# A change to a kernel

A Trainium2 kernel in Tile. Each change is traced through the code before it is run; then its result is given, and at the end why.

## The inputs

From the reference program:

~~~python
kernel_name = 'mk_metaformer_d2_conv_nchw96_1d9c43'
~~~

The reference program's inputs, by name, type and shape:

~~~text
x: float32 [2, 96, 96, 96]
L0_conv_in_proj_w: float32 [384, 96]
L0_conv_off1_w: float32 [192, 192, 3, 3]
L0_conv_off1_b: float32 [192]
L0_conv_bn_gamma: float32 [192]
L0_conv_bn_beta: float32 [192]
L0_conv_bn_mean: float32 [192]
L0_conv_bn_var: float32 [192]
L0_conv_off2_w: float32 [2, 192, 1, 1]
L0_conv_x_proj_weight: float32 [4, 38, 192]
L0_conv_dt_projs_weight: float32 [4, 192, 6]
L0_conv_dt_projs_bias: float32 [4, 192]
L0_conv_A_logs: float32 [768, 16]
L0_conv_Ds: float32 [768]
L0_conv_ln_gamma: float32 [192]
L0_conv_ln_beta: float32 [192]
L0_conv_out_proj_w: float32 [96, 192]
L0_ffn_W1: float32 [384, 96]
L0_ffn_b1: float32 [384]
L0_ffn_W2: float32 [96, 384]
L0_ffn_b2: float32 [96]
L1_conv_kv_w: float32 [192, 96]
L1_conv_q_w: float32 [96, 96]
L1_conv_lepe_w: float32 [96, 1, 5, 5]
L1_conv_lepe_b: float32 [96]
L1_conv_proj_w: float32 [96, 96]
L1_conv_proj_b: float32 [96]
L1_ffn_W1: float32 [384, 96]
L1_ffn_b1: float32 [384]
L1_ffn_W2: float32 [96, 384]
L1_ffn_b2: float32 [96]
~~~

## The kernel

This version passes the check below. Parts that the changes do not touch are left out, as marked.

~~~python
from contextlib import ExitStack
import concourse.bass as bass
import concourse.tile as tile
from concourse import mybir
from concourse.masks import make_identity
from concourse._compat import with_exitstack
F32 = mybir.dt.float32
HP = mybir.dt.float16
BF = mybir.dt.bfloat16
F8 = mybir.dt.float8e5
AF = mybir.ActivationFunctionType
ALU = mybir.AluOpType
AX = mybir.AxisListType
PSUM = bass.MemoryType.PSUM
DRAM = bass.MemoryType.DRAM
NB = 2
C = 96
HW = 96
NTOK = HW * HW
WIN = 6
NW = HW // WIN
SEQ = WIN * WIN
T = WIN * HW
# ... lines 24 to 31 stand in the diff
HD = 32
CELLS = HW // 2
NCELL = CELLS * CELLS
EPS_LNC = 1e-6
# ... lines 36 to 65 stand in the diff
            nc.tensor.matmul(
# ... lines 67 to 77 stand in the diff
            nc.tensor.matmul(
                py[:C, c, :H2],
                w.w2[:, m, :],
                h8[:, m, c * H2 : (c + 1) * H2],
                start=(m == 0),
                stop=(m == NM - 1),
# ... lines 84 to 91 stand in the diff
    def quantized(src, shape, name, keep8):
        f = tmp.tile(shape, F32, tag=name, name=pre + name)
        nc.sync.dma_start(f, src)
        q = (const if keep8 else tmp).tile(shape, F8, tag=pre + name + "q", name=pre + name + "q")
        nc.vector.tensor_copy(q, f, saturate=False)
        if keep8:
            return q
        g = const.tile(shape, F32, tag=pre + name + "g", name=pre + name + "g")
        nc.vector.tensor_copy(g, q)
        return g
    w.w1 = quantized(W1t, [C, HID], "w1", True)
    w.w2 = quantized(W2t, [128, NM, C], "w2", True)
# ... lines 104 to 110 stand in the diff
        nc.sync.dma_start(t, a[name])
        return t
    k.w_in = load("in_proj", [C, 4 * C])
    k.w_c1 = load("off1", [C, 2, 9, 2 * C])
    k.w_out = load("out_proj", [C, 2, C])
    k.dt_b = load("dt_b", [C, KG, 2])
    k.ln_g = load("ln_g", [C, 2])
    k.ln_b = load("ln_b", [C, 2])
    bnv = tmp.tile([C, 5, 2], F32, tag="bnv", name="bnv")
    nc.sync.dma_start(bnv, a["bn"])
    k.bn_s = cp.tile([C, 2], F32, tag="bn_s", name="bn_s")
    k.bn_t = cp.tile([C, 2], F32, tag="bn_t", name="bn_t")
    nc.scalar.activation(k.bn_s, bnv[:, 4, :], AF.Sqrt, bias=k.eps5[:C])
    nc.vector.reciprocal(k.bn_s, k.bn_s)
    nc.vector.tensor_tensor(k.bn_s, k.bn_s, bnv[:, 1, :], ALU.mult)
    nc.vector.tensor_tensor(k.bn_t, bnv[:, 0, :], bnv[:, 3, :], ALU.subtract)
    nc.vector.tensor_tensor(k.bn_t, k.bn_t, k.bn_s, ALU.mult)
    nc.vector.tensor_tensor(k.bn_t, k.bn_t, bnv[:, 2, :], ALU.add)
    off2 = tmp.tile([C, 4], F32, tag="off2", name="off2")
    nc.sync.dma_start(off2, a["off2"])
    k.w_off = cp.tile([C, 4, C], F32, tag="w_off", name="w_off")
    nc.vector.tensor_copy(k.w_off, off2.unsqueeze(2).to_broadcast([C, 4, C]))
    xp = tmp.tile([C, 2, KG, 6 + 2 * NS], F32, tag="xp", name="xp")
    nc.sync.dma_start(xp, a["x_proj"])
    k.w_dl = cp.tile([C, 2, 2, C], F32, tag="w_dl", name="w_dl")
# ... lines 136 to 189 stand in the diff
            nc.tensor.matmul(
                pi[:C, c, : 4 * HW],
                k.w_in[:, half * C : (half + 1) * C],
                xn[:, 4 * c : 4 * c + 4, :],
# ... lines 194 to 204 stand in the diff
        for c in range(2):
            nc.tensor.matmul(
                pz[:C, c, :H2],
                k.w_in[:, (2 + half) * C : (3 + half) * C],
                xn[:, 1 + 3 * c : 4 + 3 * c, :],
# ... lines 210 to 221 stand in the diff
        for ih in range(2):
            for tap in range(9):
                dy, dx = tap // 3, tap % 3
                for c in range(2):
                    nc.tensor.matmul(
                        pc[:C, c, :H2],
                        k.w_c1[:, ih, tap, oh * C : (oh + 1) * C],
                        xin[:, ih, 3 * c + dy : 3 * c + dy + 3, dx : dx + HW],
                        start=(n == 0),
# ... lines 231 to 244 stand in the diff
            for c in range(2):
                nc.tensor.matmul(
                    po[:C, c, :H2],
                    k.w_off[:, 2 * half + yx, :],
                    t[:, half, c * H2 : (c + 1) * H2],
# ... lines 250 to 302 stand in the diff
                    nc.tensor.matmul(
                        pt[:C, c, :H2],
                        k.w_dt[:, kg, half * C : (half + 1) * C],
                        xd[:, c, :],
# ... lines 307 to 408 stand in the diff
                )
            else:
                for c in range(2):
                    rows = yv[:, c].rearrange("p (w i j) -> p w i j", i=WIN, j=WIN)
                    nc.vector.tensor_tensor(
                        rows,
                        rows,
# ... lines 416 to 513 stand in the diff
        pool = lambda name, bufs, **kw: at.enter_context(tc.tile_pool(name=name, bufs=bufs, **kw))
        big = pool("att", 1)
        wk = pool("attw", 3)
        ps = pool("ps_s", 2, space=PSUM)
        pa = pool("ps_a", 2, space=PSUM)
# ... lines 519 to 521 left out
        for n0 in range(0, nblk, 12):
            pv = ps.tile([128, 3, 512], F32, tag="s", name="pv")
            for n in range(12):
                nc.tensor.matmul(
                    pv[:, n // 4, (n % 4) * C : (n % 4 + 1) * C],
                    xn[:, (n0 + n) * 128 : (n0 + n + 1) * 128],
# ... lines 528 to 537 left out
        for n0 in range(0, NTOK, 1536):
            pk = ps.tile([128, 3, 512], F32, tag="s", name="pk")
            for i in range(3):
                nc.tensor.matmul(
                    pk[:C, i, :], W.k, xn[:, n0 + i * 512 : n0 + (i + 1) * 512], start=True, stop=True
                )
            nc.scalar.copy(kH[:, n0 : n0 + 1536], pk[:C].rearrange("p i n -> p (i n)"))
# ... lines 545 to 560 left out
        for m in range(NCELL // 128):
            m18 = wk.tile([128, HEADS, NTOK // 512], F32, tag="m18", name="m18")
            for g in range(NTOK // 512):
                pm = ps.tile([128, 3, 512], F32, tag="s", name="pm")
                for hd in range(HEADS):
                    hs = slice(hd * HD, (hd + 1) * HD)
# ... lines 567 to 577 left out
        pt = pa.tile([128, 512], F32, tag="a", name="pt")
# ... lines 579 to 593 left out
        for mc in range(6):
# ... lines 595 to 597 left out
            for n in range(nblk):
# ... lines 599 to 607 left out
                for hd in range(HEADS):
                    hs = slice(hd * HD, (hd + 1) * HD)
# ... lines 610 to 626 left out
            for hd, row, lo, hi, i in parts:
# ... lines 628 to 630 left out
                pb = ps.tile([128, 3, 512], F32, tag="s", name="pb")
# ... lines 632 to 640 left out
                r0 = 1 + 8 * mc + lo // CELLS
# ... lines 642 to 647 left out
def _l1_rows(k, P, W, ffn, xn, xs, dist, x2, out, q):
    nc = k.nc
    R = 2 * WIN
    i0 = q * WIN
    rows = xn.rearrange("p (i r w) -> p i r w", r=2, w=HW)[:, i0 : i0 + WIN]
# ... lines 653 to 675 left out
    nc.scalar.activation(p9, p9, AF.Exp, scale=C**-0.5)
# ... lines 677 to 683 left out
    for g in range(4):
        lo, hi = max(y0 + 4 * g, 0), min(y0 + 4 * g + 4, HW)
# ... lines 686 to 695 left out
    for t in range(25):
        di, dj = t // 5, t % 5
        src = vch[:, di : di + R, dj : dj + HW]
# ... lines 699 to 705 left out
    for r in range(2):
        for t in range(9):
            di, dj = t // 3, t % 3
            pb = P.ps.tile(k.pshape, F32, tag="p", name="pb2")
            for i in range(WIN):
                nc.tensor.matmul(
                    pb[:C, i // 3, (i % 3) * HW : (i % 3 + 1) * HW],
                    p9[:, r * WIN + i, t : t + 1].to_broadcast([HW, C]),
                    k.ident[:HW, :HW],
# ... lines 715 to 717 left out
            ft = P.wk.tile([C, WIN, HW], F32, tag="ft", name="ft", bufs=3)
            for c in range(2):
                a0 = i0 + di + 3 * c
                nc.vector.tensor_tensor(
                    ft[:, 3 * c : 3 * c + 3].rearrange("p i (w s) -> p i w s", s=2),
                    pb[:C, c, :H2].rearrange("p (i w s) -> p i w s", i=3, s=2),
                    dist[:, a0 : a0 + 3, dj : dj + CELLS]
                    .unsqueeze(3)
                    .to_broadcast([C, 3, CELLS, 2]),
                    ALU.mult,
                )
            nc.gpsimd.tensor_tensor(accr[:, :, r], accr[:, :, r], ft, ALU.add)
    xr = P.wk.tile([C, 2 * T], F32, tag="xr", name="xr", bufs=2)
    nc.sync.dma_start(xr, x2[:, q * 2 * T : (q + 1) * 2 * T])
    af = acc.rearrange("p r w -> p (r w)")
    for c2 in range(2):
        pp = P.ps.tile(k.pshape, F32, tag="p", name="pp2")
        for c in range(2):
            n0 = c2 * T + c * H2
            nc.tensor.matmul(pp[:C, c, :H2], W.p, af[:, n0 : n0 + H2], start=True, stop=True)
        x3 = P.wk.tile([C, T], F32, tag="x3", name="x3", bufs=2)
        nc.vector.scalar_tensor_tensor(
            x3.rearrange("p (c n) -> p c n", c=2),
            pp[:C, :, :H2],
            W.pb,
            xr[:, c2 * T : (c2 + 1) * T].rearrange("p (c n) -> p c n", c=2),
            ALU.add,
# ... lines 745 to 751 stand in the diff
    nc = k.nc
    with ExitStack() as st:
        pool = lambda name, bufs, **kw: st.enter_context(tc.tile_pool(name=name, bufs=bufs, **kw))
        cp = pool("l1c", 1)
        W = Ctx()
        def load(name, shape):
            t = cp.tile(shape, F32, tag=name, name=name)
# ... lines 759 to 762 left out
        W.pb, W.lb, W.lw = load("proj_b", [C, 1]), load("lepe_b", [C, 1]), load("lepe_w", [C, 25])
        with tc.tile_pool(name="l1t", bufs=1) as tmp:
            ffn = _ffn_weights(k, cp, tmp, "f1", a["W1_1"], a["b1_1"], a["W2_1"], a["b2_1"])
        img = pool("img", 1)
        for b in range(NB):
            xn = img.tile([C, NTOK], F32, tag="xn", name="xn")
            xs = img.tile([C, CELLS + 2, CELLS + 2], F32, tag="xs", name="xs")
            dist = img.tile([C, CELLS + 2, CELLS + 2], F32, tag="dist", name="dist")
            nc.gpsimd.memset(xs, 0.0)
            nc.gpsimd.memset(dist, 0.0)
            with ExitStack() as ns:
                npool = ns.enter_context(tc.tile_pool(name="nrm", bufs=2))
                nps = ns.enter_context(tc.tile_pool(name="ps_n", bufs=3, space=PSUM))
                k.pshape = [128, 2, 512]
                for s in range(NW):
                    xt = npool.tile([C, 2, H2], F32, tag="xt", name="xt1")
                    nc.sync.dma_start(
# ... lines 780 to 786 stand in the diff
                    cells = xs[:, 1 + 3 * s : 4 + 3 * s, 1 : CELLS + 1]
                    nc.vector.tensor_tensor(cells, hs[:, 0:6:2], hs[:, 1:6:2], ALU.add)
                    nc.vector.tensor_scalar(cells, cells, 0.25, None, ALU.mult)
            _l1_attention(k, tc, W, xn, xs, dist)
            with ExitStack() as rs:
                P = Ctx()
                P.wk = rs.enter_context(tc.tile_pool(name="rw", bufs=1))
                P.ps = rs.enter_context(tc.tile_pool(name="ps_r", bufs=3, space=PSUM))
                P.p1 = rs.enter_context(tc.tile_pool(name="ps_l", bufs=2, space=PSUM))
                for q in range(CELLS // WIN):
                    _l1_rows(k, P, W, ffn, xn, xs, dist, x2d[b], out[b], q)
@with_exitstack
def tile_metaformer(ctx: ExitStack, tc: tile.TileContext, a, out):
# ... lines 800 to 805 stand in the diff
    def filled(name, shape, v):
        t = const.tile(shape, F32, tag=name, name=name)
        nc.gpsimd.memset(t, v)
        return t
    k.mean96 = filled("mean96", [C, C], 1.0 / C)
    k.mean192 = filled("mean192", [C, C], 1.0 / (2 * C))
    k.ones = filled("ones", [128, 32], 1.0)
    k.onesb = const.tile([128, 128], BF, tag="onesb", name="onesb")
# ... lines 814 to 819 stand in the diff
    _layer1(k, tc, a, x2d, out)
def _laid_out(i):
    import numpy as np
    by2 = lambda v: v.reshape(2, C).T
    l0, l1 = "L0_conv_", "L1_conv_"
    kv = i[l1 + "kv_w"].reshape(HEADS, 2, HD, C).transpose(3, 1, 0, 2).reshape(C, 2, C)
    a = {
        "x": i["x"],
        "in_proj": i[l0 + "in_proj_w"].T,
# ... lines 829 to 833 left out
        "x_proj": i[l0 + "x_proj_weight"].reshape(KG, 6 + 2 * NS, 2, C).transpose(3, 2, 0, 1),
        "dt_w": i[l0 + "dt_projs_weight"].transpose(0, 2, 1),
        "dt_b": i[l0 + "dt_projs_bias"].reshape(KG, 2, C).transpose(2, 0, 1),
        "A_logs": i[l0 + "A_logs"]
        .reshape(KG, 2, 8, NG, NS)
        .transpose(4, 2, 0, 1, 3)
        .reshape(128, KG * 2 * NG),
        "Ds": i[l0 + "Ds"].reshape(KG, 2, C).transpose(2, 0, 1),
        "ln_g": by2(i[l0 + "ln_gamma"]),
        "ln_b": by2(i[l0 + "ln_beta"]),
        "out_proj": i[l0 + "out_proj_w"].T.reshape(2, C, C).transpose(1, 0, 2),
        "k_w": kv[:, 0],
        "v_w": kv[:, 1],
        "q_w": i[l1 + "q_w"].T,
# ... lines 848 to 875 left out
~~~

## The check

Each version is built for the chip and then run in the instruction-level simulator with its race detector on. The run must end, and the outputs must be finite and agree with the reference within bounds. A version can fail by a data race, a semaphore race, a deadlock, NaN or inf, wrong values, a read of memory that it has not written, or a refusal by the build. The simulator fills memory that was never written with NaN and refuses most reads of bytes that still belong to an earlier tile. Tile gives a tile its slot at its first write; tiles of one tag take their slots in the order in which the code first writes them, while other ready work may be reordered; a deadlock over slots is found when the kernel is built.

## Change 1, to the kernel above

~~~diff
--- before.py
+++ after.py
@@ -24,8 +24,11 @@
 H2 = T // 2
 NS = 16
 KG = 4
+NQ = 4
+CB = 32
+NBL = C // CB
+PAST = 1e33
 NG = 12
-U = 3
 HID = 384
 NM = HID // 128
 HEADS = 3
@@ -36,30 +39,40 @@
 EPS = 1e-5
 class Ctx:
     pass
-def _ln(k, pool, psum, ptag, x, eps, out, pre):
+def _all(steps):
+    for _ in steps:
+        pass
+def _ln(k, pool, psum, ptag, x, eps, out, pre, tags=None, bufs=None):
     nc = k.nc
     n = x.shape[2]
+    t0, t1 = tags or (pre + "xc", pre + "sq")
     mu = psum.tile(k.pshape, F32, tag=ptag, name=pre + "mu")
     for c in range(2):
         nc.tensor.matmul(mu[:C, c, :n], k.mean96, x[:, c, :], start=True, stop=True)
-    xc = pool.tile([C, 2, n], F32, tag=pre + "xc", name=pre + "xc")
+    yield
+    xc = pool.tile([C, 2, n], F32, tag=t0, name=pre + "xc", bufs=bufs)
     nc.vector.tensor_tensor(xc, x, mu[:C, :2, :n], ALU.subtract)
-    sq = pool.tile([C, 2, n], F32, tag=pre + "sq", name=pre + "sq")
+    sq = pool.tile([C, 2, n], F32, tag=t1, name=pre + "sq", bufs=bufs)
     nc.scalar.activation(sq, xc, AF.Square)
+    yield
     va = psum.tile(k.pshape, F32, tag=ptag, name=pre + "va")
     for c in range(2):
         nc.tensor.matmul(va[:C, c, :n], k.mean96, sq[:, c, :], start=True, stop=True)
-    rs = pool.tile([C, 2, n], F32, tag=pre + "sq", name=pre + "rs")
-    nc.scalar.activation(rs, va[:C, :2, :n], AF.Sqrt, bias=eps[:C])
-    nc.vector.reciprocal(rs, rs)
+    yield
+    rs = sq
+    nc.scalar.activation(rs, va[:C, :2, :n], AF.Ln, bias=eps[:C])
+    nc.scalar.activation(rs, rs, AF.Exp, scale=-0.5)
+    yield
     kw = {"saturate": False} if out.dtype == F8 else {}
     nc.vector.tensor_tensor(out, xc, rs, ALU.mult, **kw)
-def _ffn(k, pool, psum, ptag, w, x1, out):
+    yield
+def _ffn(k, pool, psum, ptag, w, x1, out, tags=None, bufs=None):
     nc = k.nc
     x1v = x1.rearrange("p (c n) -> p c n", c=2)
     xq = pool.tile([C, 2, H2], F8, tag="fxq", name="fxq")
-    _ln(k, pool, psum, ptag, x1v, k.eps5, xq, "f")
+    yield from _ln(k, pool, psum, ptag, x1v, k.eps5, xq, "f", tags, bufs)
     h16 = pool.tile([128, NM, T], HP, tag="fh16", name="fh16")
+    h8 = pool.tile([128, NM, T], F8, tag="fh8", name="fh8")
     for m in range(NM):
         ph = psum.tile(k.pshape, F32, tag=ptag, name="fph")
         for c in range(2):
@@ -67,11 +80,12 @@
                 ph[:, c, :H2], w.w1[:, m * 128 : (m + 1) * 128], xq[:, c, :], start=True, stop=True
             )
         nc.scalar.copy(h16[:, m, :].rearrange("p (c n) -> p c n", c=2), ph[:, :2, :H2])
+        yield
         nc.vector.tensor_scalar(
             h16[:, m, :], h16[:, m, :], w.b1[:, m : m + 1], 0.0, ALU.add, ALU.max
         )
-    h8 = pool.tile([128, NM, T], F8, tag="fh8", name="fh8")
     nc.vector.tensor_copy(h8, h16, saturate=False)
+    yield
     py = psum.tile(k.pshape, F32, tag=ptag, name="fpy")
     for c in range(2):
         for m in range(NM):
@@ -84,8 +98,10 @@
             )
     y16 = pool.tile([C, T], HP, tag="fy16", name="fy16")
     nc.scalar.copy(y16.rearrange("p (c n) -> p c n", c=2), py[:C, :2, :H2])
+    yield
     nc.vector.tensor_scalar(y16, y16, w.b2, None, ALU.add)
     nc.vector.tensor_tensor(out, x1, y16, ALU.add)
+    yield
 def _ffn_weights(k, const, tmp, pre, W1t, b1t, W2t, b2t):
     nc = k.nc
     w = Ctx()
@@ -104,7 +120,7 @@
     w.b1 = quantized(b1t, [128, NM], "b1", False)
     w.b2 = quantized(b2t, [C, 1], "b2", False)
     return w
-def _l0_weights(k, a, cp, tmp):
+def _l0_weights(k, a, cp, tmp, ps, dram):
     nc = k.nc
     def load(name, shape):
         t = cp.tile(shape, F32, tag=name, name=name)
@@ -136,54 +152,86 @@
     nc.vector.memset(k.w_dl, 0.0)
     k.w_dt = cp.tile([C, KG, 2 * C], F32, tag="w_dt", name="w_dt")
     nc.vector.memset(k.w_dt, 0.0)
+    k.w_bc = cp.tile([C, 2, 2, 3, 2, NS], F32, tag="w_bc", name="w_bc")
     for kg in range(KG):
-        o, row = kg % 2, kg // 2 * 6
-        nc.vector.tensor_copy(k.w_dl[:, :, o, row : row + 6], xp[:, :, kg, 0:6])
-        nc.sync.dma_start(k.w_dt[row : row + 6, kg, :], a["dt_w"][kg])
-    k.w_bc = cp.tile([C, 2, KG, 2, 128], F32, tag="w_bc", name="w_bc")
-    for half in range(2):
-        for kg in range(KG):
-            nc.vector.tensor_copy(
-                k.w_bc[:, half, kg].rearrange("p b (n d) -> p b n d", n=NS),
-                xp[:, half, kg, 6:]
-                .rearrange("p (b n) -> p b n", b=2)
-                .unsqueeze(3)
-                .to_broadcast([C, 2, NS, 8]),
-            )
-    k.A = cp.tile([128, KG * 2 * NG], F32, tag="A", name="A")
-    nc.sync.dma_start(k.A, a["A_logs"])
-    nc.scalar.activation(k.A, k.A, AF.Exp)
-    nc.vector.tensor_scalar(k.A, k.A, -1.0, None, ALU.mult)
+        o, kk = kg % 2, kg // 2
+        nc.vector.tensor_copy(k.w_dl[:, :, o, kk * 6 : kk * 6 + 6], xp[:, :, kg, 0:6])
+        nc.sync.dma_start(k.w_dt[kk * 6 : kk * 6 + 6, kg, :], a["dt_w"][kg])
+        for j in range(3):
+            src = xp[:, :, kg, 6 : 6 + NS] if j < 2 else xp[:, :, kg, 6 + NS :]
+            nc.vector.tensor_copy(k.w_bc[:, :, o, j, kk, :], src)
+    k.selb = cp.tile([2 * CB, 2, NQ, 128], F32, tag="selb", name="selb")
+    for j in range(2):
+        rows = slice(CB * j, CB * j + CB)
+        for kk in range(2):
+            c0 = CB * j + NS * kk
+            for i in range(NQ):
+                nc.vector.tensor_copy(
+                    k.selb[rows, kk, i].rearrange("p (q c) -> p q c", c=CB),
+                    k.ident[rows, c0 + i : c0 + NS : NQ].unsqueeze(2).to_broadcast([CB, NQ, CB]),
+                )
+    k.fold = cp.tile([128, CB], F32, tag="fold", name="fold")
+    nc.vector.tensor_reduce(
+        k.fold, k.ident.rearrange("p (q c) -> p c q", c=CB), AX.X, ALU.add
+    )
+    ad = dram.tile([NS, KG * 2, C], F32, tag="ad", name="ad")
+    src = a["A_logs"].rearrange("(n d) (k g) -> n d k g", n=NS, g=NG)
+    for n in range(NS):
+        nc.sync.dma_start(ad[n].rearrange("k (d g) -> d k g", g=NG), src[n])
+    na = KG * 2 * NBL
+    at = tmp.tile([NQ * na, 128], F32, tag="at", name="at")
+    rows = ad.rearrange("(q i) k (b c) -> i (k b) q c", i=NQ, c=CB)
+    for i in range(NQ):
+        nc.sync.dma_start(
+            at[i * na : (i + 1) * na, :].rearrange("p (q c) -> p q c", c=CB), rows[i]
+        )
+    pa = ps.tile([128, 128], F32, tag="pa", name="pa")
+    nc.tensor.transpose(pa[:, : NQ * na], at, k.ident[: NQ * na, : NQ * na])
+    k.A = cp.tile([128, NQ, KG, 2, NBL], F32, tag="A", name="A")
+    Af = k.A.rearrange("p i k h b -> p (i k h b)")
+    nc.scalar.activation(Af, pa[:, : NQ * na], AF.Exp)
+    nc.vector.tensor_scalar(Af, Af, -1.0, -1e-30, ALU.mult, ALU.min)
     ds4 = tmp.tile([C, KG, 2], F32, tag="ds4", name="ds4")
     nc.sync.dma_start(ds4, a["Ds"])
     k.Dsum = cp.tile([C, 2], F32, tag="Dsum", name="Dsum")
     nc.vector.tensor_tensor(k.Dsum, ds4[:, 0], ds4[:, 1], ALU.add)
     nc.vector.tensor_tensor(k.Dsum, k.Dsum, ds4[:, 2], ALU.add)
     nc.vector.tensor_tensor(k.Dsum, k.Dsum, ds4[:, 3], ALU.add)
-    k.sel = cp.tile([128, 11 + C], F32, tag="sel", name="sel")
-    nc.vector.memset(k.sel, 0.0)
-    nc.vector.tensor_reduce(
-        k.sel[:, 11:107].rearrange("p (d g) -> p d g", g=NG)[:, :, 0],
-        k.ident.rearrange("p (n d) -> p d n", n=NS),
-        AX.X,
-        ALU.add,
-    )
-def _l0_front(k, P, x, b, s):
+def _l0_front(k, P, f, x, b, s):
     nc = k.nc
-    f = Ctx()
     r0 = WIN * s - 1
     lo, hi = max(r0, 0), min(r0 + 8, HW)
-    f.xt = P.hand.tile([C, 8, HW], F32, tag="xt", name="xt")
+    temp = lambda shape, name: P.front.tile(shape, F32, tag="g", name=name, bufs=5)
+    half2 = lambda v: v.rearrange("p (c n) -> p c n", c=2)
+    xt = temp([C, 8, HW], "xt")
     if lo > r0:
-        nc.gpsimd.memset(f.xt[:, 0, :], 0.0)
+        nc.gpsimd.memset(xt[:, 0, :], 0.0)
     if hi < r0 + 8:
-        nc.gpsimd.memset(f.xt[:, 7, :], 0.0)
-    nc.sync.dma_start(f.xt[:, lo - r0 : hi - r0, :], x[b, :, lo:hi, :])
-    xn = P.front.tile([C, 8, HW], F32, tag="xn", name="xn")
-    halves = lambda t: t.rearrange("p (c r) w -> p c (r w)", c=2)
-    _ln(k, P.front, P.ps, "p", halves(f.xt), k.eps6, halves(xn), "a")
+        nc.gpsimd.memset(xt[:, 7, :], 0.0)
+    nc.sync.dma_start(xt[:, lo - r0 : hi - r0, :], x[b, :, lo:hi, :])
     xin = P.front.tile([C, 2, 8, HW + 2], F32, tag="xin", name="xin")
     nc.gpsimd.memset(xin[:, :, :, 0 : HW + 2 : HW + 1], 0.0)
+    yield
+    halves = lambda v: v.rearrange("p (c r) w -> p c (r w)", c=2)
+    mu = P.ps.tile(k.pshape, F32, tag="p", name="amu")
+    for c in range(2):
+        nc.tensor.matmul(mu[:C, c, :384], k.mean96, halves(xt)[:, c, :], start=True, stop=True)
+    yield
+    xc = temp([C, 2, 384], "axc")
+    nc.vector.tensor_tensor(xc, halves(xt), mu[:C, :, :384], ALU.subtract)
+    rs = temp([C, 2, 384], "ars")
+    nc.scalar.activation(rs, xc, AF.Square)
+    yield
+    va = P.ps.tile(k.pshape, F32, tag="p", name="ava")
+    for c in range(2):
+        nc.tensor.matmul(va[:C, c, :384], k.mean96, rs[:, c, :], start=True, stop=True)
+    yield
+    nc.scalar.activation(rs, va[:C, :, :384], AF.Ln, bias=k.eps6[:C])
+    nc.scalar.activation(rs, rs, AF.Exp, scale=-0.5)
+    yield
+    xn = temp([C, 8, HW], "xn")
+    nc.gpsimd.tensor_tensor(halves(xn), xc, rs, ALU.mult)
+    yield
     for half in range(2):
         pi = P.ps.tile(k.pshape, F32, tag="p", name="pi")
         for c in range(2):
@@ -194,11 +242,13 @@
                 start=True,
                 stop=True,
             )
+        yield
         for c in range(2):
             nc.scalar.copy(
                 xin[:, half, 4 * c : 4 * c + 4, 1 : HW + 1],
                 pi[:C, c, : 4 * HW].rearrange("p (r w) -> p r w", w=HW),
             )
+        yield
     f.zs = P.hand.tile([C, 2, T], F32, tag="zs", name="zs")
     for half in range(2):
         pz = P.ps.tile(k.pshape, F32, tag="p", name="pz")
@@ -210,12 +260,14 @@
                 start=True,
                 stop=True,
             )
+        yield
         nc.scalar.activation(
             f.zs[:, half].rearrange("p (w c i j) -> p c i w j", w=NW, c=2, i=3),
             pz[:C, :, :H2].rearrange("p c (i w j) -> p c i w j", i=3, w=NW),
             AF.Silu,
         )
-    t = P.front.tile([C, 2, T], F32, tag="g", name="t", bufs=3)
+        yield
+    t = temp([C, 2, T], "t")
     for oh in range(2):
         pc = P.ps.tile(k.pshape, F32, tag="p", name="pc")
         n = 0
@@ -231,14 +283,16 @@
                         stop=(n == 17),
                     )
                 n += 1
+                yield
         nc.scalar.activation(
-            t[:, oh].rearrange("p (c n) -> p c n", c=2),
+            half2(t[:, oh]),
             pc[:C, :, :H2],
             AF.Gelu,
             bias=k.bn_t[:, oh : oh + 1],
             scale=k.bn_s[:, oh : oh + 1],
         )
-    fr = P.front.tile([C, 2, WIN, HW], F32, tag="fr", name="fr")
+        yield
+    fr = temp([C, 2, WIN, HW], "fr")
     for yx in range(2):
         po = P.ps.tile(k.pshape, F32, tag="p", name="po")
         for half in range(2):
@@ -250,53 +304,81 @@
                     start=(half == 0),
                     stop=(half == 1),
                 )
+        yield
         nc.scalar.activation(
             fr[:, yx].rearrange("p (c r) w -> p c (r w)", c=2), po[:C, :, :H2], AF.Tanh
         )
+        yield
     nc.vector.tensor_scalar(fr, fr, 0.5, 0.5, ALU.mult, ALU.add)
-    fy = fr[:, 0].unsqueeze(1).to_broadcast([C, 2, WIN, HW])
-    fx = fr[:, 1].unsqueeze(1).to_broadcast([C, 2, WIN, HW])
-    v = xin[:, :, 1:8, 1 : HW + 1]
-    dif = P.front.tile([C, 2, 7, HW], F32, tag="g", name="dif", bufs=3)
-    nc.vector.tensor_tensor(dif, xin[:, :, 1:8, 2 : HW + 2], v, ALU.subtract)
-    top = P.front.tile([C, 2, WIN, HW], F32, tag="g", name="top", bufs=3)
-    nc.vector.tensor_tensor(top, dif[:, :, 0:6], fx, ALU.mult)
-    nc.vector.tensor_tensor(top, top, v[:, :, 0:6], ALU.add)
-    bot = P.front.tile([C, 2, WIN, HW], F32, tag="g", name="bot", bufs=3)
-    nc.vector.tensor_tensor(bot, dif[:, :, 1:7], fx, ALU.mult)
-    nc.vector.tensor_tensor(bot, bot, v[:, :, 1:7], ALU.add)
-    nc.vector.tensor_tensor(bot, bot, top, ALU.subtract)
-    nc.vector.tensor_tensor(bot, bot, fy, ALU.mult)
-    f.xs = [P.hand.tile([C, 2, T], F32, tag=f"xs{o}", name=f"xs{o}") for o in range(2)]
+    yield
+    xs0 = P.hand.tile([C, 2, T], F32, tag="xs0", name="xs0")
+    xs1 = P.front.tile([C, 2, T], F32, tag="xs1", name="xs1")
+    f.xs0 = xs0
+    dif = temp([C, 2, 7, HW], "dif")
+    top = temp([C, 2, WIN, HW], "top")
+    bot = temp([C, 2, WIN, HW], "bot")
+    fy, fx = fr[:, 0], fr[:, 1]
+    g = nc.gpsimd
     for half in range(2):
-        nc.vector.tensor_tensor(
-            f.xs[0][:, half].rearrange("p (w i j) -> p i w j", w=NW, i=WIN),
+        v = xin[:, half, 1:8, 1 : HW + 1]
+        g.tensor_tensor(dif[:, half], xin[:, half, 1:8, 2 : HW + 2], v, ALU.subtract)
+        g.tensor_tensor(top[:, half], dif[:, half, 0:6], fx, ALU.mult)
+        yield
+        g.tensor_tensor(top[:, half], top[:, half], v[:, 0:6], ALU.add)
+        g.tensor_tensor(bot[:, half], dif[:, half, 1:7], fx, ALU.mult)
+        yield
+        g.tensor_tensor(bot[:, half], bot[:, half], v[:, 1:7], ALU.add)
+        g.tensor_tensor(bot[:, half], bot[:, half], top[:, half], ALU.subtract)
+        yield
+        g.tensor_tensor(bot[:, half], bot[:, half], fy, ALU.mult)
+        g.tensor_tensor(
+            xs0[:, half].rearrange("p (w i j) -> p i w j", w=NW, i=WIN),
             top[:, half].rearrange("p i (w j) -> p i w j", w=NW),
             bot[:, half].rearrange("p i (w j) -> p i w j", w=NW),
             ALU.add,
         )
-        nc.gpsimd.tensor_copy(
-            f.xs[1][:, half].rearrange("p (w j i) -> p w j i", w=NW, j=WIN),
-            f.xs[0][:, half].rearrange("p (w i j) -> p w j i", w=NW, i=WIN),
-        )
-    f.dl, f.du = [None] * KG, [None] * KG
-    for o in range(2):
+        yield
+        g.tensor_copy(
+            xs1[:, half].rearrange("p (w j i) -> p w j i", w=NW, j=WIN),
+            xs0[:, half].rearrange("p (w i j) -> p w j i", w=NW, i=WIN),
+        )
+        yield
+    f.dl, f.du, f.bc, f.cd = [None] * KG, [None] * KG, [None] * 2, [None] * 2
+    for o, xs in enumerate((xs0, xs1)):
+        pb = P.ps.tile(k.pshape, F32, tag="p", name="pb")
+        for half in range(2):
+            for c in range(2):
+                nc.tensor.matmul(
+                    pb[: 3 * CB, c, :H2],
+                    k.w_bc[:, half, o].rearrange("p j k n -> p (j k n)"),
+                    xs[:, half, c * H2 : (c + 1) * H2],
+                    start=(half == 0),
+                    stop=(half == 1),
+                )
+        yield
+        f.bc[o] = P.hand.tile([3 * CB, T], F32, tag=f"bc{o}", name=f"bc{o}")
+        nc.scalar.copy(half2(f.bc[o]), pb[: 3 * CB, :, :H2])
+        f.cd[o] = P.dram.tile([2, NQ, NQ, T], F32, tag="c_d", name="c_d")
+        nc.sync.dma_start(f.cd[o].rearrange("k q i t -> (k q i) t"), f.bc[o][2 * CB : 3 * CB, :])
         pd = P.ps.tile(k.pshape, F32, tag="p", name="pd")
         for half in range(2):
             for c in range(2):
                 nc.tensor.matmul(
                     pd[:C, c, :H2],
                     k.w_dl[:, half, o, :],
-                    f.xs[o][:, half, c * H2 : (c + 1) * H2],
+                    xs[:, half, c * H2 : (c + 1) * H2],
                     start=(half == 0),
                     stop=(half == 1),
                 )
+        yield
         xd = P.front.tile([C, 2, H2], F32, tag="xd", name="xd")
         nc.scalar.copy(xd, pd[:C, :, :H2])
         for kk in range(2):
             kg = o + 2 * kk
-            dl = P.front.tile([C, 2, T], F32, tag="dl", name="dl")
-            du = P.front.tile([C, 2, T], F32, tag="du", name="du")
+            dl = temp([C, 2, T], "dl")
+            du = temp([C, 2, T], "du")
+            f.dl[kg] = P.dram.tile([2, CB, NBL, T], F32, tag="dl_d", name="dl_d")
+            f.du[kg] = P.dram.tile([2, CB, NBL, T], F32, tag="du_d", name="du_d")
             for half in range(2):
                 pt = P.ps.tile(k.pshape, F32, tag="p", name="pt")
                 for c in range(2):
@@ -307,102 +389,228 @@
                         start=True,
                         stop=True,
                     )
+                yield
                 bias = k.dt_b[:, kg, half : half + 1]
-                e = P.front.tile([C, 2, H2], F32, tag="e", name="e")
-                nc.scalar.activation(e, pt[:C, :, :H2], AF.Abs, bias=bias)
+                e = P.front.tile([C, T], F32, tag="e", name="e", bufs=2)
+                nc.scalar.activation(half2(e), pt[:C, :, :H2], AF.Abs, bias=bias)
+                r = P.front.tile([C, T], F32, tag="r", name="r", bufs=2)
+                nc.scalar.activation(half2(r), pt[:C, :, :H2], AF.Relu, bias=bias)
                 nc.scalar.activation(e, e, AF.Exp, scale=-1.0)
-                r = P.front.tile([C, 2, H2], F32, tag="r", name="r")
-                nc.vector.tensor_scalar(r, pt[:C, :, :H2], bias, 0.0, ALU.add, ALU.max)
-                w = P.front.tile([C, 2, H2], F32, tag="w", name="w")
-                nc.vector.tensor_scalar(w, e, 1.0, None, ALU.add)
+                w = dl[:, half]
+                nc.scalar.activation(w, e, AF.Identity, bias=k.one[:C])
+                yield
                 nc.vector.scalar_tensor_tensor(e, w, 1.0, e, ALU.subtract, ALU.subtract)
                 nc.scalar.activation(w, w, AF.Ln)
-                nc.vector.tensor_tensor(w, w, e, ALU.subtract)
-                nc.vector.tensor_tensor(
-                    dl[:, half].rearrange("p (c n) -> p c n", c=2), w, r, ALU.add
-                )
-            nc.vector.tensor_tensor(du, dl, f.xs[o], ALU.mult)
-            f.dl[kg] = P.dram.tile([2, C, T], F32, tag="dl_d", name="dl_d")
-            f.du[kg] = P.dram.tile([2, C, T], F32, tag="du_d", name="du_d")
-            nc.sync.dma_start(f.dl[kg].rearrange("h p t -> p h t"), dl)
-            nc.sync.dma_start(f.du[kg].rearrange("h p t -> p h t"), du)
-    return f
-def _repeated(d, half, g0):
-    return (
-        d[half]
-        .rearrange("(d g) t -> d g t", g=NG)[:, g0 : g0 + U, :]
-        .rearrange("d g t -> d (g t)")
-        .unsqueeze(0)
-        .to_broadcast([NS, 8, U * T])
+                yield
+                g.tensor_tensor(r, r, e, ALU.subtract)
+                g.tensor_tensor(w, w, r, ALU.add)
+                yield
+                g.tensor_tensor(du[:, half], w, xs[:, half], ALU.mult)
+                g.memset(w[:, (SEQ - 1 if kk else 0) :: SEQ], PAST)
+                yield
+            for n in range(NBL):
+                for src, dst in ((dl, f.dl[kg]), (du, f.du[kg])):
+                    nc.sync.dma_start(
+                        dst[:, :, n, :].rearrange("h c t -> c h t"), src[CB * n : CB * n + CB]
+                    )
+            yield
+def _l0_back(k, P, f, ffn, res, dst):
+    nc = k.nc
+    Y = f.Y
+    half2 = lambda v: v.rearrange("p (c n) -> p c n", c=2)
+    temp = lambda name: P.back.tile([C, T], F32, tag="b", name=name, bufs=3)
+    xr = P.back.tile([C, T], F32, tag="xr", name="xr")
+    nc.sync.dma_start(xr.rearrange("p (i w) -> p i w", w=HW), res)
+    mu = P.ps.tile(k.pshape, F32, tag="p", name="ymu")
+    for c in range(2):
+        for half in range(2):
+            nc.tensor.matmul(
+                mu[:C, c, :H2],
+                k.mean192,
+                Y[:, half, c * H2 : (c + 1) * H2],
+                start=(half == 0),
+                stop=(half == 1),
+            )
+    yield
+    Yv = Y.rearrange("p h (c n) -> p h c n", c=2)
+    nc.vector.tensor_tensor(
+        Yv, Yv, mu[:C, :, :H2].unsqueeze(1).to_broadcast([C, 2, 2, H2]), ALU.subtract
     )
-def _l0_scan(k, P, f):
+    yield
+    va = P.ps.tile(k.pshape, F32, tag="p", name="yva")
+    for half in range(2):
+        sq = temp("ysq")
+        nc.scalar.activation(sq, Y[:, half], AF.Square)
+        for c in range(2):
+            nc.tensor.matmul(
+                va[:C, c, :H2],
+                k.mean192,
+                sq[:, c * H2 : (c + 1) * H2],
+                start=(half == 0),
+                stop=(half == 1),
+            )
+        yield
+    rs = temp("yrs")
+    nc.scalar.activation(half2(rs), va[:C, :, :H2], AF.Ln, bias=k.eps5[:C])
+    nc.scalar.activation(rs, rs, AF.Exp, scale=-0.5)
+    yield
+    for half in range(2):
+        Yh = Y[:, half]
+        nc.vector.scalar_tensor_tensor(
+            Yh, Yh, k.ln_g[:, half : half + 1], rs, ALU.mult, ALU.mult
+        )
+        nc.vector.scalar_tensor_tensor(
+            Yh, Yh, k.ln_b[:, half : half + 1], f.zs[:, half], ALU.add, ALU.mult
+        )
+        yield
+    pp = P.ps.tile(k.pshape, F32, tag="p", name="pp")
+    for c in range(2):
+        for half in range(2):
+            nc.tensor.matmul(
+                pp[:C, c, :H2],
+                k.w_out[:, half, :],
+                Y[:, half, c * H2 : (c + 1) * H2],
+                start=(half == 0),
+                stop=(half == 1),
+            )
+    yield
+    x1 = P.back.tile([C, T], F32, tag="x1", name="x1")
+    x1v, xrv = (v.rearrange("p (i w) -> p i w", w=HW) for v in (x1, xr))
+    for c in range(2):
+        cols = slice(c * HW // 2, (c + 1) * HW // 2)
+        nc.vector.tensor_tensor(
+            x1v[:, :, cols].rearrange("p i (w j) -> p w i j", j=WIN),
+            xrv[:, :, cols].rearrange("p i (w j) -> p w i j", j=WIN),
+            pp[:C, c, :H2].rearrange("p (w i j) -> p w i j", i=WIN, j=WIN),
+            ALU.add,
+        )
+    yield
+    x2 = P.back.tile([C, T], F32, tag="x2", name="x2")
+    yield from _ffn(k, P.back, P.ps, "p", ffn, x1, x2, tags=("b", "b"), bufs=3)
+    nc.sync.dma_start(dst, x2)
+    yield
+def _layer0(k, tc, a, x, x2d):
     nc = k.nc
-    Y = P.back.tile([C, 2, T], F32, tag="Y", name="Y")
-    for o in range(2):
-        bc = []
-        for kk in range(2):
-            t = P.bc.tile([128, 2, T], F32, tag="bc", name="bc")
-            for j in range(2):
-                pb = P.ps.tile(k.pshape, F32, tag="p", name="pb")
-                for half in range(2):
-                    for c in range(2):
-                        nc.tensor.matmul(
-                            pb[:, c, :H2],
-                            k.w_bc[:, half, o + 2 * kk, j, :],
-                            f.xs[o][:, half, c * H2 : (c + 1) * H2],
-                            start=(half == 0),
-                            stop=(half == 1),
-                        )
-                nc.scalar.copy(t[:, j].rearrange("p (c n) -> p c n", c=2), pb[:, :, :H2])
-            bc.append(t)
-        for half in range(2):
-            py = P.ps.tile(k.pshape, F32, tag="y", name="py", bufs=1)
-            n, last = 0, 2 * NG - 1
-            for kk in range(2):
-                kg = o + 2 * kk
-                for g0 in range(0, NG, U):
-                    dA = P.rep.tile([128, U, T], F32, tag="dA", name="dA", bufs=3)
-                    h = P.rep.tile([128, U, T], F32, tag="h", name="h", bufs=4)
-                    nc.sync.dma_start(
-                        dA.rearrange("p g t -> p (g t)"), _repeated(f.dl[kg], half, g0)
-                    )
-                    nc.sync.dma_start(
-                        h.rearrange("p g t -> p (g t)"), _repeated(f.du[kg], half, g0)
-                    )
-                    for g in range(U):
-                        i = (kg * 2 + half) * NG + g0 + g
-                        nc.scalar.activation(dA[:, g], dA[:, g], AF.Exp, scale=k.A[:, i : i + 1])
-                    first = 0 if kk == 0 else SEQ - 1
-                    nc.vector.memset(
-                        dA.rearrange("p g (w t) -> p (g w) t", t=SEQ)[:, :, first], 0.0
-                    )
-                    nc.vector.tensor_tensor(
-                        h, h, bc[kk][:, 0].unsqueeze(1).to_broadcast([128, U, T]), ALU.mult
-                    )
-                    d0 = dA.rearrange("p g t -> p (g t)")
-                    d1 = h.rearrange("p g t -> p (g t)")
-                    if kk:
-                        d0, d1 = d0[:, ::-1], d1[:, ::-1]
-                    nc.vector.tensor_tensor_scan(d1, d0, d1, 0.0, ALU.mult, ALU.add)
-                    nc.gpsimd.tensor_tensor(
-                        h, h, bc[kk][:, 1].unsqueeze(1).to_broadcast([128, U, T]), ALU.mult
-                    )
-                    for g in range(U):
-                        for c in range(2):
-                            nc.tensor.matmul(
-                                py[:C, c, :H2],
-                                k.sel[:, 11 - g0 - g : 11 - g0 - g + C],
-                                h[:, g, c * H2 : (c + 1) * H2],
-                                start=(n == 0),
-                                stop=(n == last),
-                            )
-                        n += 1
-            yv = Y[:, half].rearrange("p (c n) -> p c n", c=2)
+    with ExitStack() as st:
+        P = Ctx()
+        pool = lambda name, bufs, **kw: st.enter_context(tc.tile_pool(name=name, bufs=bufs, **kw))
+        cp = pool("l0c", 1)
+        P.dram = pool("scr", 8, space=DRAM)
+        with ExitStack() as ws:
+            tmp = ws.enter_context(tc.tile_pool(name="l0t", bufs=1))
+            wps = ws.enter_context(tc.tile_pool(name="l0p", bufs=1, space=PSUM))
+            _l0_weights(k, a, cp, tmp, wps, P.dram)
+            ffn = _ffn_weights(k, cp, tmp, "f0", a["W1_0"], a["b1_0"], a["W2_0"], a["b2_0"])
+        P.front = pool("front", 1)
+        P.hand = pool("hand", 2)
+        P.rep = pool("rep", 2)
+        P.back = pool("back", 1)
+        P.ps = pool("ps0", 1, space=PSUM)
+        k.pshape = [128, 2, 512]
+        stripes = [(b, s) for b in range(NB) for s in range(NW)]
+        F = [Ctx() for _ in stripes]
+        secs = [(n, o, h, kk) for n in range(len(stripes)) for o in range(2) for h in range(2)
+                for kk in range(2)]
+        rep, dec, cre, brp, hs = {}, {}, {}, {}, {}
+        def load_section(s):
+            if s >= len(secs):
+                return
+            n, o, h, kk = secs[s]
+            kg = o + 2 * kk
+            tiles = []
+            for name, d in (("dlr", F[n].dl[kg]), ("dur", F[n].du[kg])):
+                t = P.rep.tile([128, NBL, T], F32, tag=name, name=name)
+                nc.sync.dma_start(
+                    t.rearrange("p b t -> p (b t)"),
+                    d[h].rearrange("c b t -> c (b t)").unsqueeze(0).to_broadcast([NQ, CB, NBL * T]),
+                )
+                tiles.append(t)
+            rep[s] = tiles
+        def decay(j):
+            s, i = divmod(j, NQ)
+            if s >= len(secs):
+                return
+            n, o, h, kk = secs[s]
+            c_rep = P.rep.tile([128, T], F32, tag="cre", name="cre", bufs=3)
+            nc.sync.dma_start(
+                c_rep, F[n].cd[o][kk, :, i, :].unsqueeze(1).to_broadcast([NQ, CB, T])
+            )
+            cre[j] = c_rep
+            dA = P.rep.tile([128, 2, NBL, H2], F32, tag="dA", name="dA", bufs=3)
+            for blk in range(NBL):
+                nc.scalar.activation(
+                    dA[:, :, blk, :],
+                    rep[s][0][:, blk, :].rearrange("p (c n) -> p c n", c=2),
+                    AF.Exp,
+                    scale=k.A[:, i, o + 2 * kk, h, blk : blk + 1],
+                )
+            dec[j] = dA
+        def b_rows(u):
+            j, c = divmod(u, 2)
+            s, i = divmod(j, NQ)
+            if s >= len(secs):
+                return
+            n, o, h, kk = secs[s]
+            pB = P.ps.tile([128, 512], F32, tag="B", name="pB", bufs=2)
+            rows = slice(CB * c, CB * c + CB)
+            nc.tensor.matmul(
+                pB[:, :H2],
+                k.selb[rows, kk, i, :],
+                F[n].bc[o][rows, c * H2 : (c + 1) * H2],
+                start=True,
+                stop=True,
+            )
+            brp[u] = pB
+        def scan(u):
+            j, c = divmod(u, 2)
+            s, i = divmod(j, NQ)
+            kk = secs[s][3]
+            toks = slice(c * H2, (c + 1) * H2)
+            bp = P.ps.tile([128, 1024], F32, tag="b", name="bp")
+            bv = bp[:, : NBL * H2]
+            nc.vector.tensor_tensor(
+                bv.rearrange("p (b n) -> p b n", b=NBL),
+                rep[s][1][:, :, toks],
+                brp.pop(u)[:, :H2].unsqueeze(1).to_broadcast([128, NBL, H2]),
+                ALU.mult,
+            )
+            h = P.rep.tile([128, NBL, H2], F32, tag="h", name="h", bufs=4)
+            hv = h.rearrange("p b n -> p (b n)")
+            dv = dec[j][:, c].rearrange("p b n -> p (b n)")
+            if kk:
+                hv, dv, bv = hv[:, ::-1], dv[:, ::-1], bv[:, ::-1]
+            nc.vector.tensor_tensor_scan(hv, dv, bv, 0.0, ALU.mult, ALU.add)
+            nc.gpsimd.tensor_tensor(
+                h, h, cre[j][:, toks].unsqueeze(1).to_broadcast([128, NBL, H2]), ALU.mult
+            )
+            hs[u] = h
+        def states(u):
+            j, c = divmod(u, 2)
+            s, i = divmod(j, NQ)
+            n, o, h, kk = secs[s]
+            if u % 16 == 0:
+                P.py = P.ps.tile(k.pshape, F32, tag="y", name="py")
+            ht = hs.pop(u)
+            for blk in range(NBL):
+                nc.tensor.matmul(
+                    P.py[CB * blk : CB * blk + CB, c, :H2],
+                    k.fold,
+                    ht[:, blk, :],
+                    start=(kk == 0 and i == 0),
+                    stop=(kk == 1 and i == NQ - 1),
+                )
+        def collect(u):
+            n, o, h, kk = secs[u // 8]
+            f = F[n]
+            py = P.py
+            if o == 0 and h == 0:
+                f.Y = P.hand.tile([C, 2, T], F32, tag="Y", name="Y")
+            yv = f.Y[:, h].rearrange("p (c n) -> p c n", c=2)
             if o == 0:
                 nc.vector.scalar_tensor_tensor(
                     yv,
-                    f.xs[0][:, half].rearrange("p (c n) -> p c n", c=2),
-                    k.Dsum[:, half : half + 1],
+                    f.xs0[:, h].rearrange("p (c n) -> p c n", c=2),
+                    k.Dsum[:, h : h + 1],
                     py[:C, :, :H2],
                     ALU.mult,
                     ALU.add,
@@ -416,98 +624,50 @@
                         py[:C, c, :H2].rearrange("p (w j i) -> p w i j", i=WIN, j=WIN),
                         ALU.add,
                     )
-    return Y
-def _l0_back(k, P, f, Y, ffn, dst):
-    nc = k.nc
-    mu = P.ps.tile(k.pshape, F32, tag="p", name="ymu")
-    for c in range(2):
-        for half in range(2):
-            nc.tensor.matmul(
-                mu[:C, c, :H2],
-                k.mean192,
-                Y[:, half, c * H2 : (c + 1) * H2],
-                start=(half == 0),
-                stop=(half == 1),
-            )
-    Yv = Y.rearrange("p h (c n) -> p h c n", c=2)
-    nc.vector.tensor_tensor(
-        Yv, Yv, mu[:C, :, :H2].unsqueeze(1).to_broadcast([C, 2, 2, H2]), ALU.subtract
-    )
-    va = P.ps.tile(k.pshape, F32, tag="p", name="yva")
-    for half in range(2):
-        sq = P.back.tile([C, T], F32, tag="ysq", name="ysq")
-        nc.scalar.activation(sq, Y[:, half], AF.Square)
-        for c in range(2):
-            nc.tensor.matmul(
-                va[:C, c, :H2],
-                k.mean192,
-                sq[:, c * H2 : (c + 1) * H2],
-                start=(half == 0),
-                stop=(half == 1),
-            )
-    rs = P.back.tile([C, T], F32, tag="yrs", name="yrs")
-    nc.scalar.activation(
-        rs.rearrange("p (c n) -> p c n", c=2), va[:C, :, :H2], AF.Sqrt, bias=k.eps5[:C]
-    )
-    nc.vector.reciprocal(rs, rs)
-    nc.vector.tensor_tensor(Y, Y, rs.unsqueeze(1).to_broadcast([C, 2, T]), ALU.mult)
-    for half in range(2):
-        nc.vector.tensor_scalar(
-            Y[:, half],
-            Y[:, half],
-            k.ln_g[:, half : half + 1],
-            k.ln_b[:, half : half + 1],
-            ALU.mult,
-            ALU.add,
-        )
-    nc.vector.tensor_tensor(Y, Y, f.zs, ALU.mult)
-    pp = P.ps.tile(k.pshape, F32, tag="p", name="pp")
-    for c in range(2):
-        for half in range(2):
-            nc.tensor.matmul(
-                pp[:C, c, :H2],
-                k.w_out[:, half, :],
-                Y[:, half, c * H2 : (c + 1) * H2],
-                start=(half == 0),
-                stop=(half == 1),
-            )
-    x1 = P.back.tile([C, WIN, HW], F32, tag="x1", name="x1")
-    for c in range(2):
-        cols = slice(c * HW // 2, (c + 1) * HW // 2)
-        nc.vector.tensor_tensor(
-            x1[:, :, cols].rearrange("p i (w j) -> p w i j", j=WIN),
-            f.xt[:, 1:7, cols].rearrange("p i (w j) -> p w i j", j=WIN),
-            pp[:C, c, :H2].rearrange("p (w i j) -> p w i j", i=WIN, j=WIN),
-            ALU.add,
-        )
-    x2 = P.back.tile([C, T], F32, tag="x2", name="x2", bufs=2)
-    _ffn(k, P.back, P.ps, "p", ffn, x1.rearrange("p i w -> p (i w)"), x2)
-    nc.sync.dma_start(dst, x2)
-def _layer0(k, tc, a, x, x2d):
-    nc = k.nc
-    with ExitStack() as st:
-        P = Ctx()
-        pool = lambda name, bufs, **kw: st.enter_context(tc.tile_pool(name=name, bufs=bufs, **kw))
-        cp = pool("l0c", 1)
-        with tc.tile_pool(name="l0t", bufs=1) as tmp:
-            _l0_weights(k, a, cp, tmp)
-            ffn = _ffn_weights(k, cp, tmp, "f0", a["W1_0"], a["b1_0"], a["W2_0"], a["b2_0"])
-        P.front = pool("front", 1)
-        P.hand = pool("hand", 2)
-        P.bc = pool("bc", 3)
-        P.rep = pool("rep", 3)
-        P.back = pool("back", 1)
-        P.dram = pool("scr", 8, space=DRAM)
-        P.ps = pool("ps0", 3, space=PSUM)
-        k.pshape = [128, 2, 512]
-        stripes = [(b, s) for b in range(NB) for s in range(NW)]
-        ready = _l0_front(k, P, x, *stripes[0])
-        for n, (b, s) in enumerate(stripes):
-            f = ready
-            Y = _l0_scan(k, P, f)
-            if n + 1 < len(stripes):
-                ready = _l0_front(k, P, x, *stripes[n + 1])
-            _l0_back(k, P, f, Y, ffn, x2d[b, :, s * T : (s + 1) * T])
+        def back(n):
+            b, s = stripes[n]
+            return _l0_back(
+                k, P, F[n], ffn, x[b, :, s * WIN : (s + 1) * WIN, :], x2d[b, :, s * T : (s + 1) * T]
+            )
+        front = lambda n: _l0_front(k, P, F[n], x, *stripes[n])
+        nu, lag = 64, 2
+        _all(front(0))
+        load_section(0)
+        decay(0)
+        decay(1)
+        b_rows(0)
+        total = len(secs) * 8
+        for u in range(total + lag + 2):
+            n, v = divmod(u, nu)
+            if u < total:
+                if u % 8 == 0:
+                    load_section(u // 8 + 1)
+                if u % 2 == 0:
+                    decay(u // 2 + 2)
+                b_rows(u + 1)
+                scan(u)
+            if 0 <= u - lag < total:
+                states(u - lag)
+            if u >= lag + 1 and (u - lag - 1) % 16 == 15:
+                collect(u - lag - 1)
+            if u >= total:
+                continue
+            if v == lag + 2:
+                steps = []
+                if n:
+                    steps.append(back(n - 1))
+                if n + 1 < len(stripes):
+                    steps.append(front(n + 1))
+                done = 0
+            if v > lag + 1:
+                want = k.nsteps * (v - lag - 1) // (nu - 9 - lag - 1)
+                while steps and (done < want or v >= nu - 9):
+                    try:
+                        next(steps[0])
+                        done += 1
+                    except StopIteration:
+                        steps.pop(0)
+        _all(back(len(stripes) - 1))
 def _l1_attention(k, tc, W, xn, xs, dist):
     nc = k.nc
     with ExitStack() as at:
@@ -745,7 +905,7 @@
             ALU.add,
         )
         y = P.wk.tile([C, T], F32, tag="y", name="y", bufs=2)
-        _ffn(k, P.wk, P.ps, "p", ffn, x3, y)
+        _all(_ffn(k, P.wk, P.ps, "p", ffn, x3, y))
         row = q * R + c2 * WIN
         nc.sync.dma_start(out[:, row : row + WIN, :].rearrange("c r w -> c (r w)"), y)
 def _layer1(k, tc, a, x2d, out):
@@ -780,7 +940,7 @@
                         xt.rearrange("p c n -> p (c n)"), x2d[b, :, s * T : (s + 1) * T]
                     )
                     xo = xn[:, s * T : (s + 1) * T]
-                    _ln(k, npool, nps, "p", xt, k.eps6, xo.rearrange("p (c n) -> p c n", c=2), "n")
+                    _all(_ln(k, npool, nps, "p", xt, k.eps6, xo.rearrange("p (c n) -> p c n", c=2), "n"))
                     hs = npool.tile([C, WIN, CELLS], F32, tag="hs", name="hs")
                     xw = xo.rearrange("p (i w t) -> p i w t", w=CELLS, t=2)
                     nc.vector.tensor_tensor(hs, xw[:, :, :, 0], xw[:, :, :, 1], ALU.add)
@@ -800,6 +960,7 @@
     nc = tc.nc
     k = Ctx()
     k.nc = nc
+    k.nsteps = 150
     const = ctx.enter_context(tc.tile_pool(name="const", bufs=1))
     k.ident = const.tile([128, 128], F32, tag="ident", name="ident")
     make_identity(nc, k.ident)
@@ -814,6 +975,7 @@
     nc.gpsimd.memset(k.onesb, 1.0)
     k.eps6 = filled("eps6", [128, 1], EPS_LNC)
     k.eps5 = filled("eps5", [128, 1], EPS)
+    k.one = filled("one", [128, 1], 1.0)
     scratch = ctx.enter_context(tc.tile_pool(name="x2d", bufs=1, space=DRAM))
     x2d = scratch.tile([NB, C, NTOK], F32, tag="x2d", name="x2d")
     _layer0(k, tc, a, a["x"], x2d)
~~~

### Trace

1. Hunks in order.
 - Constants: `NQ = 4`, `CB = 32`, `NBL = 3`, `PAST = 1e33`; `U` goes.
 - `_ln`, `_ffn`: become generators with optional tags; Sqrt and reciprocal become Ln and Exp.
 - `_l0_weights`: new `w_bc`, `selb`, `fold`, `A`, through DRAM tile `ad`, `at` and PSUM `pa`.
 - `_l0_front`: generator; temporaries share tag `g` (5 slots); `bc`, `cd`, `dl`, `du` put in `f`; GpSimd does more.
 - `_l0_scan` is replaced by `load_section`, `decay`, `b_rows`, `scan`, `states`, `collect`; PSUM tags `p`, `B`, `b`, `y`.
 - `_l0_back`: generator, tag `b` (3 slots), `xr` reloaded from DRAM.
 - `_layer0`: driver loop with `nu, lag = 64, 2`.
 - Layer 1 calls are wrapped in `_all`; `k.nsteps` and `k.one` are added.

2. PSUM space. `p` [128,2,512] takes 2 banks, `B` has 2 slots of 1 bank, `b` [128,1024] takes 2, `y` takes 2. The total is 8, which is exactly the 8 banks per partition. `wps` ends with `ws` before `ps0` opens.

3. SBUF, bytes per partition. Front: 5*5376 (`dif` is the largest) + 6272 + 4608 + 2304 + 4608 + 4608 = 49280. Hand: 2*(4608*3 + 2304*2) = 36864. Rep: 4*6912 + 3*2304 + 3*6912 + 4*3456 = 69120. Back: 6912 + 2304 + 576 + 3456 + 1728 + 1152 + 2304 + 2304 = 20736. These give 176000. `l0c` holds about 29200 (`w_c1` 13824, `selb` 4096, `w_dt` 3072, the rest small) and `const` about 1700. The sum is near 206900 against about 212,800, so it fits.

4. Does `A` match the new layout? `ad` is [n, (kg half), channel]. `rows` gives i, (k b), q, c with n = 4q+i, and k stride 96 = 3*32 merges with b. `at` is [96,128]; its transpose puts partition q*32+c against column i*24 + (kg,half,b), the shape of `k.A`. The operand shapes agree, and `pa[:, :96]` is fully written before the Exp.

5. `w_bc` columns are j*32+kk*16+n: B, B again, C. `selb` row 32j+16kk+4q+i is 1 for partition group q, from `k.ident[rows, c0 + i : c0 + NS : NQ]`, four columns. `b_rows` reads rows 0-31 for c=0 and 32-63 for c=1. Are two row tiles a bank hazard? `pB` alternates over two slots, so even u and odd u use different banks. The Trainium skill's PSUM page bars two row tiles from one bank at once; each slot always serves one row tile. Closed.

6. Scan resets. `g.memset(w[:, ...:: SEQ], PAST)` follows the `du` product. Since `ALU.min` keeps A at or below -1e-30, A*1e33 is at most -1000 and Exp gives 0. H2 = 288 is 8 whole windows, so every half and block begins with a reset, in either direction. The product for `bp` has one PSUM input (`pB`) and the scan one (`bv`), within the one-PSUM-input rule of the PSUM page. The GpSimd multiply touches only `h` and `cre`, both SBUF.

7. Slots of `rep`. At u=8s, `load_section(s+1)` reuses the slot of s-1. Its last `dur` read is in `scan(8s-1)`, and its last `dlr` read is `decay(4s-1)`, issued at u=8s-6. Both are earlier. For `dA`, at u=2m `decay(m+2)` needs a third slot beside m and m+1; three exist. Four `h` slots cover a lag of two.

8. Is the next stripe ready when loaded? v=56 calls `load_section` for section 8(n+1); the condition `v >= nu - 9` drains all steps at v=55. `F[n+1].dl`, `.du`, `.bc` and `.cd` are then set. In `front`, the live `g` tiles include `fr`, `dif`, `top`, `bot`, later `dl`, `du`: no more than five are needed together. `dl_d` is a DRAM tile, 4 per stripe.

9. `states`, first trips. At u=2, `states(0)` meets `if u % 16 == 0` and creates py0. `states(0)` writes c=0 and `states(1)` c=1, each with start, three quadrants 0-31, 32-63, 64-95. Units 0 to 15 cover kk 0 and 1 and i 0 to 3; stop falls at units 14 and 15. `states(15)` runs at u=17, so py0 is complete after loop trip 17.

10. When is py0 collected? The condition is `(u - lag - 1) % 16 == 15`, so u-3 = 15 and u = 18. In that same trip the earlier line `if 0 <= u - lag < total: states(u - lag)` calls `states(16)`. There 16 % 16 == 0, so `P.py = P.ps.tile(k.pshape, F32, tag="y", name="py")` rebinds `P.py` to py1. Only afterwards does `collect(15)` run, with `py = P.py`. Does anything keep py0? `collect` takes no tile argument, and no dictionary stores py. It reads py1.

11. What does py1 hold then? `states(16)` has s=2, i=0, c=0, so it wrote only `P.py[CB*blk : CB*blk+CB, 0, :H2]`. Bank c=1 of py1 gets its first matmul from `states(17)`, traced at u=19. `collect(15)` has o=0, h=0 and reads `py[:C, :, :H2]`, both banks. Tag `y` has one slot, so the c=1 bytes are those py0 wrote and py1 has not. Scheduling does not help: tile dependencies follow tracing order, so the write of `states(17)` is a later write after this read. The read meets bytes still belonging to the earlier tile.

12. Middle and last trips. At u=34, `states(32)` precedes `collect(31)`, with the same result. At the end, u=total+2 runs `collect(total-1)` with no `states`, so only the last collection gets the right tile. Does the single slot deadlock? py0 is touched only by matmuls through unit 15, so its release waits on nothing later; py1 can take the slot.

13. Remaining places. `back(n-1)` is made at v=4, after the last collection of stripe n-1 at v=2, so `Y` exists. `_ln` and `_ffn` are consumed by `_all` or `yield from` everywhere. In `_ln`, `rs = sq` is overwritten after the variance matmuls read it, in tracing order. `k.one` is filled before `_layer0`.

14. Weighing. Build-side checks of space, operands and slots close. Step 11 is certain on any schedule and occurs in the first stripe, before an output exists. Even had the bytes been readable, the values would be wrong; the refused read of the unwritten half of py1 comes first. The forecast is a read of memory still holding another tile's data.

Verdict before the run: it reads memory that it has not written, or goes out of bounds (chance of passing: 3 in 100).

### Result

The version read memory that it had not written, or went out of bounds.

~~~text
RuntimeError: Attempt to read data for psum tensor py_940 (id: 72) accessed memory that's potentially conflicting with
  - py_632 (line 592, id: 31)
~~~

## Trying a fix

Steps 10 and 11 found it: py_940 is the tile `collect` reads through the rebound `P.py`, and py_632 (id 31) the earlier tile on those bytes. Collection before the rebinding makes `collect` read the finished tile.

~~~diff
--- before.py
+++ after.py
@@ -647,8 +647,8 @@
                 b_rows(u + 1)
                 scan(u)
+            if u >= lag + 1 and (u - lag - 1) % 16 == 15:
+                collect(u - lag - 1)
             if 0 <= u - lag < total:
                 states(u - lag)
-            if u >= lag + 1 and (u - lag - 1) % 16 == 15:
-                collect(u - lag - 1)
             if u >= total:
                 continue
~~~

At u=18 `collect(15)` now reads the tile that `states(15)` completed at u=17, and only then does `states(16)` take the `y` slot. The final collection at u=total+2 still runs, and `back` is still made two trips after it. No space is added, and no tile is held longer than its next user allows. The remaining risk is a value error or a race in later stripes that the early stop hid. Chance of passing: 85 in 100.

The patched version passed the check.

The run confirms that the swapped calls pass the whole check, so no second fault shows in later stripes; the patched version was not run on a chip. The patch cures the fault and gives up no part of the change: with one `y` slot, the next tile's first write has to follow the read of the finished one in any case. The forecast's two trips hold for the last collection of each stripe but the last: it falls at v=2 and `back(n - 1)` is made at v=4. The last stripe's `back` is made when the loop has ended, still after the collection at u=total+2.

## Why change 1 failed

The rule that decides the case comes from the check's description: most reads of bytes that still belong to an earlier tile are refused. Before the change, `py` was local to `_l0_scan` and was read before the next one was made.

A chip would be harmed (not run). By the Trainium skill's PSUM page, the start matmuls of `states(16)` overwrite the finished sum in half c=0, so `Y` would take a first partial of the next sum there. Half c=1 would still hold the old sum.

The trace in hindsight. The forecast was right. Step 10 decided it, by placing `states(16)` ahead of `collect(15)` in the trip u=18; step 11 added the unwritten half c=1 and the single slot. The recount agrees: 2 + 2 + 2 + 2 = 8 banks; 49280 + 36864 + 69120 + 20736 = 176000 bytes; 32 stripes of 64 units give 2048, so only the last collection, at u=2050, has no `states` before it. The patched version passes with the same pools, operands and loads, which settles for the check the doubts on space, slots and operand legality in steps 2 to 8.

To carry over. When a software-pipelined loop hands a tile on through one shared name such as `P.py`, walk the trip where the producer rebinds the name and check that the consumer of the finished tile is traced before it. With one slot, check too that the new tile's first write comes after that read.
